# A change to a kernel

A Trainium2 kernel in raw Bass for eight cores. Each change is traced through the code before it is run; then its result is given, and at the end why.

## The inputs

The reference program's inputs, by name, type and shape, before any split over the cores:

~~~text
L0_attn_x: float32 [8, 2048, 1024]
L0_attn_Wqa: float32 [1024, 64]
L0_attn_Wqb: float32 [64, 1024]
L0_attn_Wkva: float32 [1024, 32]
L0_attn_Wkvb: float32 [32, 512]
L0_attn_Wout: float32 [1024, 1024]
L0_attn_bout: float32 [1024]
L0_ffn_wqkv: float32 [2, 1024, 1536]
L0_ffn_q_scale: float32 [2, 64]
L0_ffn_k_scale: float32 [2, 64]
L0_ffn_wo: float32 [2, 512, 1024]
L0_ffn_ln_g: float32 [2, 1024]
L0_ffn_ln_b: float32 [2, 1024]
L0_ffn_w1: float32 [2, 1024, 5460]
L0_ffn_b1: float32 [2, 5460]
L0_ffn_w2: float32 [2, 2730, 1024]
L0_ffn_b2: float32 [2, 1024]
L1_attn_Wq: float32 [1024, 1024]
L1_attn_Wk: float32 [1024, 1024]
L1_attn_Wv: float32 [1024, 1024]
L1_attn_proj: float32 [64, 256]
L1_attn_Wo: float32 [1024, 1024]
L1_attn_bo: float32 [1024]
L1_ffn_w1: float32 [4096, 1024]
L1_ffn_conv_w: float32 [4096, 1, 3]
L1_ffn_conv_b: float32 [4096]
L1_ffn_w2: float32 [1024, 4096]
~~~

## The kernel

This version passes the check below. Parts that the changes do not touch are left out, as marked.

~~~python
import contextlib
import numpy as np
import concourse.bass as bass
import concourse.mybir as mybir
from concourse.bass_utils import run_bass_kernel_spmd
F32 = mybir.dt.float32
BF16 = mybir.dt.float16
B16R = mybir.dt.bfloat16
I8 = mybir.dt.int8
AF = mybir.ActivationFunctionType
ALU = mybir.AluOpType
AX = mybir.AxisListType
MAGIC = 12582912.0
S = 2048
E = 1024
NCH = 8
SBUF_LO = 16512
# ... lines 18 to 45 left out
    fr = inv_freq[:, None] * pos[None, :]
    cos = np.cos(fr)
    sin = np.sin(fr)
# ... lines 49 to 58 left out
    half = np.arange(0, DH, 2, dtype=np.float64)
# ... lines 60 to 64 left out
    scale = base[:, None] ** power[None, :]
    scale = np.concatenate([scale, scale], 0)
# ... lines 67 to 69 left out
    t["xposAq"] = np.tile(8.0 * cosq * scale, (2, 1)).astype(np.float32)
    t["xposBq"] = np.tile(8.0 * sgn * sinq * scale, (2, 1)).astype(np.float32)
    t["xposAk"] = np.tile(cosq / scale, (2, 1)).astype(np.float32)
    t["xposBk"] = np.tile(sgn * sinq / scale, (2, 1)).astype(np.float32)
# ... lines 74 to 125 left out
    w["l0f_qs"] = _lstack([np.tile(qs[l], 2)[:, None].astype(np.float32) for l in range(2)])
    w["l0f_ks"] = _lstack([np.tile(ks[l], 2)[:, None].astype(np.float32) for l in range(2)])
    def _sw(vec):
        return np.concatenate([vec[32:], vec[:32]])
    w["l0f_qs_sw"] = _lstack([np.tile(_sw(qs[l]), 2)[:, None].astype(np.float32)
                              for l in range(2)])
    w["l0f_ks_sw"] = _lstack([np.tile(_sw(ks[l]), 2)[:, None].astype(np.float32)
                              for l in range(2)])
# ... lines 134 to 176 left out
class Prog:
    def __init__(self):
        nc = bass.Bass("TRN2", target_bir_lowering=False)
        self.nc = nc
        self.dr = {}
        for name, shape, dt in DRAM_SPECS:
            self.dr[name] = nc.dram_tensor(name, list(shape), dt, kind="ExternalInput").ap()
# ... lines 184 to 190 left out
        self.pA = nc.alloc_psum_tensor("pA", [128, 2048], F32)
        self.pB = nc.alloc_psum_tensor("pB", [128, 2048], F32)
# ... lines 193 to 203 left out
    def sb(self, name, cols, dt, off, rows=128):
        size = cols * mybir.dt.size(dt)
        assert off % 32 == 0 and off + size <= SBUF_HI, (name, off, size)
        return self.nc.alloc_sbuf_tensor_at(name, [rows, cols], dt, offset=off)
    def memory(self):
        off = SBUF_LO
# ... lines 210 to 219 left out
        self.c_blkb = take("c_blkb", 128, BF16)
# ... lines 221 to 227 left out
        self.bias = {}
# ... lines 229 to 232 left out
        self.off_sca = off
        self.SCa = take("SCa", S, BF16)
        self.SCb = take("SCb", S, BF16)
        self.SC1 = take("SC1", S, F32)
        self.SC2 = take("SC2", S, F32)
        self.off_sc3 = off
        self.SC3 = take("SC3", S, F32)
        self.SC4 = take("SC4", S, F32)
        self.off_row = off
# ... lines 242 to 248 left out
        R = lambda k: self.base + k
        sb = self.sb
# ... lines 251 to 259 left out
        self.qlat = self.SCb
# ... lines 261 to 274 left out
        self.aRS = [sb(f"aRS{i}", 512, F32, R(114688 + 2048 * i)) for i in range(2)]
        self.aMX = [sb(f"aMX{i}", 8, BF16, R(118784 + 32 * i)) for i in range(4)]
        self.wob = sb("wob", 8 * E, BF16, self.off_sca)
# ... lines 278 to 285 stand in the diff
        self.tabA = sb("tabA", S, F32, R(147712))
        self.tabB = self.SC4
        self.fATT = [sb(f"fATT{c}", S, BF16, R(33024 + 4096 * c)) for c in range(4)]
# ... lines 289 to 292 left out
        self.fwob = sb("fwob", 4 * E, BF16, self.off_row)
# ... lines 294 to 301 left out
        self.W1F = [sb(f"W1F{i}", 1408, BF16, self.off_sca + 2816 * i if i < 14 else R(147712 + 2816 * (i - 14)))
# ... lines 303 to 306 left out
        self.fres = [sb(f"fres{i}", 512, F32, self.off_row + 2048 * i) for i in range(4)]
# ... lines 308 to 317 left out
        self.cVT = [sb(f"cVT{t}", 1536, BF16, R(98304 + 3072 * t)) for t in range(16)]
# ... lines 319 to 363 left out
    def semaphores(self):
# ... lines 365 to 387 left out
        self.at_na = s("at_na")
        self.at_out = s("at_out")
# ... lines 390 to 408 stand in the diff
        self.c_wv = s("c_wv")
        self.c_z = s("c_z")
# ... lines 411 to 417 stand in the diff
        self.la_q = s("la_q")
        self.la_ka = s("la_ka")
# ... lines 420 to 463 left out
        self.h_x = [self.f[f"ff_in{i}"] for i in range(4)]
        self.h_x0 = 256
# ... lines 466 to 472 stand in the diff
        self.h_o = s("h_o")
    def join(self, e):
# ... lines 475 to 518 left out
    def vector_program(self, v):
        v.wait_ge(self.s_const, 9 * 16)
        for dst, src in ((self.c_onesmb, self.c_onesm), (self.c_blkb, self.c_blkf), (self.c_e0b, self.c_e0),
                         (self.c_id16, self.c_ident)):
            v.tensor_copy(dst[:], src[:]).then_inc(self.s_cast, 1)
# ... lines 524 to 646 left out
        for t, src in ((self.c_ident, "ident"), (self.c_ones, "ones_col"), (self.c_onesm, "ones_mat"),
                       (self.c_blkf, "blk_mat"), (self.c_e0, "e0_mat"), (self.c_bias, "cbias"),
                       (self.bias["l0a_bout"], "l0a_bout")):
# ... lines 650 to 695 left out
        for tt in range(16):
# ... lines 697 to 719 left out
        sc = (self.SCa, self.SCb)
# ... lines 721 to 733 left out
        sc = (self.SCa, self.SCb)
# ... lines 735 to 749 left out
        sc = (self.SCa, self.SCb)
# ... lines 751 to 778 left out
        for tt in range(16):
# ... lines 780 to 788 left out
        pA, pB = self.pA, self.pB
# ... lines 790 to 811 left out
        for tt in range(16):
# ... lines 813 to 817 left out
        pA, pB = self.pA, self.pB
# ... lines 819 to 834 left out
        for tt in range(16):
# ... lines 836 to 839 left out
    def aattn_pe(self, t):
        pA, pB = self.pA, self.pB
        units, groups = self.aunits(), self.agroups()
        maxima = {u[0]: u[6] for u in units if u[7]}
        for what, k in self.aorder(units, groups):
# ... lines 845 to 866 left out
            elif what == "st":
                n, h, qt, first, last, entries = groups[k]
                s0 = 512 * (k % 2)
# ... lines 870 to 891 left out
    def aattn_act(self, s):
# ... lines 893 to 903 left out
        for k, (n, h, qt, first, last, entries) in enumerate(groups):
            since = 0 if first else since + 1
            s0 = 512 * (k % 2)
# ... lines 907 to 910 left out
            s.activation(self.aPT[k % 4][:, 0:width], self.pB[:, s0:s0 + width], AF.Exp,
                         scale=0.125).then_inc(self.at_exp, 1)
# ... lines 913 to 915 left out
    def aattn_dve(self, v):
        pA, pB = self.pA, self.pB
        units, groups = self.aunits(), self.agroups()
        for what, k in self.aorder(units, groups):
            if what == "scores":
                n, h, b, c0, c1, col, count, last = units[k]
                s0 = 1024 * (k % 2)
# ... lines 923 to 953 left out
    def aout_pe(self, t):
        self.wmean_pe(t)
        t.wait_ge(self.ao_w, 16)
        for oc in range(8):
# ... lines 958 to 962 left out
            for c in range(NCH):
                for nb in range(4):
                    i = t.matmul(pt[:, 512 * nb:512 * (nb + 1)], self.wob[:, E * c + 128 * oc:E * c + 128 * (oc + 1)],
                                 self.aATT[c][:, 512 * nb:512 * (nb + 1)], start=(c == 0), stop=(c == NCH - 1))
            i.then_inc(self.ao_pe, 1)
    def aout_dve(self, v):
        self.wmean_dve(v)
        for oc in range(8):
            pt = self.pA if oc % 2 == 0 else self.pB
            v.wait_ge(self.tin_in[oc % 4], 80 + 16 * (oc // 4))
            x = self.X[oc]
            v.wait_ge(self.ao_pe, oc + 1)
# ... lines 975 to 983 stand in the diff
                q.dma_start(self.park_int[c], self.INT[c][:, 1:1 + S]).then_inc(self.fpk, 16)
            q.wait_ge(self.fpk, 128)
    def fx0_act(self, s, l):
        f = self.f
# ... lines 988 to 1136 stand in the diff
        f, b0 = self.f, self.f_before[l]
        pA, pB = self.pA, self.pB
        wins = self.fwindows()
        def scores(n, qs4):
# ... lines 1141 to 1144 left out
            s0 = 1024 * (k % 2)
            if k >= 2:
                t.wait_ge(f["sp_dve"], b0["sp_dve"] + k - 1)
            q = self.QF[h][:, 512 * w + 128 * qs4:512 * w + 128 * qs4 + 128]
            if w > 0:
                key = 512 * (w - 1) + 128 * qs4
                t.matmul(pA[:, s0:s0 + 512], q, self.KF[h][:, key:key + 512], start=True, stop=False)
                t.matmul(pA[:, s0:s0 + 128], self.c_id16[:], self.c_dn16[:], start=False, stop=True)
                t.matmul(pA[:, s0 + 512:s0 + 640], q, self.KF[h][:, key + 512:key + 640], start=True, stop=False)
                m = t.matmul(pA[:, s0 + 512:s0 + 640], self.c_id16[:], self.c_up16[:], start=False, stop=True)
            else:
                n1 = 128 * (qs4 + 1)
                t.matmul(pA[:, s0:s0 + n1], q, self.KF[h][:, 0:n1], start=True, stop=False)
                m = t.matmul(pA[:, s0 + n1 - 128:s0 + n1], self.c_id16[:], self.c_up16[:], start=False, stop=True)
            m.then_inc(f["sp_pe"], 1)
        def row(n):
            if n >= len(wins):
                return
            t.wait_ge(f["sp_dve"], b0["sp_dve"] + 4 * n + 4)
            if n >= 1:
                t.wait_ge(f["row"], b0["row"] + n)
# ... lines 1166 to 1168 left out
            m.then_inc(f["tp"], 1)
        def scores_t(n, g, kk):
            h, w = wins[n]
            c0 = 512 * (kk % 2)
            if g == 0:
                t.wait_ge(f["row"], b0["row"] + n + 1)
            if kk >= 2:
                t.wait_ge(f["fexp"], b0["fexp"] + kk - 1)
# ... lines 1177 to 1181 left out
            m.then_inc(f["fqk"], 1)
# ... lines 1183 to 1216 left out
    def fattn_act(self, s, l):
        f, b0 = self.f, self.f_before[l]
        pB = self.pB
# ... lines 1220 to 1230 left out
        for n, (h, w) in enumerate(wins):
            for g, grp in enumerate(self.fgroups(w)):
                c0 = 512 * (kk % 2)
# ... lines 1234 to 1243 left out
        f, b0 = self.f, self.f_before[l]
        pA, pB = self.pA, self.pB
# ... lines 1246 to 1262 left out
            v.tensor_copy(self.QF[h][64:65, 512 * w:512 * (w + 1)], pB[0:1, 1536:2048]).then_inc(f["row"], 1)
# ... lines 1264 to 1279 left out
            v.tensor_copy(self.fO[n % 2][:], pB[:, 1024:1536]).then_inc(f["fev"], 1)
    def fattn_pool(self, g, l):
        f, b0 = self.f, self.f_before[l]
# ... lines 1283 to 1289 left out
    def ffn_sp(self, q, l):
        f, b0 = self.f, self.f_before[l]
        dst = self.fstash(l)[1]
# ... lines 1293 to 1307 left out
    def ffn_pe(self, t, l):
        f, b0 = self.f, self.f_before[l]
        pA, pB = self.pA, self.pB
        t.wait_ge(f["w1f"], b0["w1f"] + 256)
        for tt in range(4):
# ... lines 1313 to 1333 left out
            for oc in range(8):
                n = 8 * tt + oc
                c0 = 512 * (oc % 2)
# ... lines 1337 to 1345 left out
    def ffn_act(self, s, l):
        f, b0 = self.f, self.f_before[l]
        bg = self.bias["l0f_b1g"]
        for tt in range(4):
            for j in range(22):
# ... lines 1351 to 1353 left out
                s.wait_ge(f["ff_g"], b0["ff_g"] + n + 1)
                if n >= 2:
                    s.wait_ge(f["ff_mul"], b0["ff_mul"] + n - 1)
                s.activation(self.fgl[n % 2][0:m, :], self.pA[0:m, col:col + 512], AF.Gelu,
                             bias=bg[0:m, 22 * l + j:22 * l + j + 1]).then_inc(f["ff_gelu"], 1)
            if l == 0:
                for oc in range(8):
                    n = 8 * tt + oc
                    s.wait_ge(f["ff_v"], b0["ff_v"] + n + 1)
                    s.copy(self.X0B[oc][:, 1 + 512 * tt:513 + 512 * tt], self.fout[n % 3][:]).then_inc(f["x0b"], 1)
    def ffn_dve(self, v, l):
        f, b0 = self.f, self.f_before[l]
        ba, b2 = self.bias["l0f_b1a"], self.bias["l0f_b2"]
        for tt in range(4):
            if tt >= 1:
                v.wait_ge(f["ff_o"], b0["ff_o"] + 8 * tt)
            for j in range(22):
# ... lines 1371 to 1373 left out
                v.wait_ge(f["ff_a"], b0["ff_a"] + n + 1)
                v.wait_ge(f["ff_gelu"], b0["ff_gelu"] + n + 1)
                v.scalar_tensor_tensor(self.GT[j][0:m, :], self.pA[0:m, col:col + 512],
                                       ba[0:m, 22 * l + j:22 * l + j + 1], self.fgl[n % 2][0:m, :], ALU.add,
                                       ALU.mult).then_inc(f["ff_mul"], 1)
            for oc in range(8):
                n = 8 * tt + oc
                c0 = 512 * (oc % 2)
                v.wait_ge(f["ff_o"], b0["ff_o"] + n + 1)
                v.wait_ge(f[f"ff_in{n % 4}"], b0[f"ff_in{n % 4}"] + 16 * (n // 4 + 1))
                if n >= 3:
                    v.wait_ge(f[f"ff_st{n % 3}"], b0[f"ff_st{n % 3}"] + 16 * (n // 3))
                    if l == 0:
                        v.wait_ge(f["x0b"], 8 + n - 2)
                v.scalar_tensor_tensor(self.fout[n % 3][:], self.pB[:, c0:c0 + 512], b2[:, 8 * l + oc:8 * l + oc + 1],
                                       self.fres[n % 4][:], ALU.add, ALU.add).then_inc(f["ff_v"], 1)
    def fin_sp(self, q):
        for c in range(NCH):
            q.dma_start(self.X[c][:], self.park_main[c]).then_inc(self.fin_x, 16)
        for c in range(NCH):
            if c >= 2:
                q.wait_ge(self.fin_v, c - 1)
            q.dma_start(self.FIN[c % 2][:], self.park_int[c]).then_inc(self.fin_f[c % 2], 16)
        q.wait_ge(self.fin_x, 128)
# ... lines 1398 to 1404 stand in the diff
            pt = self.pA if oc % 2 == 0 else self.pB
            v.wait_ge(self.tin_in[oc % 4], 112 + 16 * (oc // 4))
            x = self.X[oc]
            v.wait_ge(self.ao_pe, 8 + oc + 1)
            v.scalar_tensor_tensor(x[:], pt[:], self.bias["l1a_bo"][:, oc:oc + 1], x[:], ALU.add,
                                   ALU.add).then_inc(self.ao_v, 1)
    def fgroups(self, w):
# ... lines 1412 to 1417 left out
        if w > 0:
            g[2].append((1, 256, 0, 256, 384, up))
            g.append([(3, 0, 0, 512, 384, up)])
            g.append([(2, 0, 0, 384, 256, up), (0, 384, 0, 128, 384, up)])
        return g
    def aunits(self):
        out = []
        count = 0
        for n in range(64):
            h, qt = n // 4, n % 4
            for b in range(4 * qt, 4 * qt + 4):
                width = 128 * (b + 1)
                for half in range(2 if width > 1024 else 1):
                    c0, c1 = 1024 * half, min(width, 1024 * (half + 1))
# ... lines 1432 to 1446 left out
    def aorder(self, units, groups):
# ... lines 1448 to 1457 left out
        for k in range(-2, len(groups)):
            before = done
            while u < len(units) and cols < ahead[k + 2] + 9216:
                n, h, b, c0, c1, col, count, last = units[u]
# ... lines 1462 to 1474 left out
    def fpre_pool(self, g, l):
        f = self.f
        dr = self.dr
        g.dma_start(self.fwob[:].rearrange("p (c n) -> p c n", c=4),
                    dr["l0f_wo"][l].rearrange("(c p) n -> p c n", p=128)).then_inc(f["wob"], 16)
        for i in range(16):
            src = dr["l0f_w1a" if i < 8 else "l0f_w1g"][l]
# ... lines 1482 to 1486 left out
        at, n = {}, 0
# ... lines 1488 to 1492 left out
        for what, k in order:
# ... lines 1494 to 1499 left out
    def fwl_sp(self, q, l):
        f, b0 = self.f, self.f_before[l]
        src, dst = self.fstash(l)
        order, at = self.fsteps()
# ... lines 1504 to 1519 left out
        f, b0 = self.f, self.f_before[l]
        order, at = self.fsteps()
# ... lines 1522 to 1532 left out
        f, b0 = self.f, self.f_before[l]
        pA, pB = self.pA, self.pB
        order, at = self.fsteps()
# ... lines 1536 to 1546 left out
        def sums(k):
            s0 = 1024 * (k % 2)
            if k >= 2:
                t.wait_ge(f["wl_v"], b0["wl_v"] + at["var", k - 2])
            for half in range(2):
                for x, c0, e in ((self.x16, s0, 1), (self.sq16, s0 + 512, 2)):
                    t.wait_ge(f["wl_c"], b0["wl_c"] + 4 * k + 2 * half + e)
                    for c in range(4 * half, 4 * half + 4):
                        m = t.matmul(pB[:, c0:c0 + 512], self.c_onesmb[:], x[:, 512 * c:512 * (c + 1)],
                                     start=(c == 0), stop=(c == 7))
            m.then_inc(f["wl_s"], 1)
# ... lines 1558 to 1567 left out
        f, b0 = self.f, self.f_before[l]
        order, at = self.fsteps()
# ... lines 1570 to 1605 left out
        f, b0 = self.f, self.f_before[l]
        pA, pB = self.pA, self.pB
        order, at = self.fsteps()
        sem, n0 = f["wl_v"], b0["wl_v"]
        bc = lambda x: x[:].rearrange("p (o t) -> p o t", o=1).to_broadcast([128, 4, 512])
        four = lambda x: x[:].rearrange("p (c t) -> p c t", c=4)
        for what, k in order:
# ... lines 1613 to 1652 left out
        w2 = self.dr["l0f_w2"][l]
# ... lines 1654 to 1663 left out
        buf, src = self.wsum_piece(k, c)
        s.dma_start(buf, src).then_inc(self.ws_in[c % 2], 16)
    def wsum_act(self, s, k, c):
        buf, src = self.wsum_piece(k, c)
# ... lines 1668 to 1677 left out
        for k, col in enumerate((self.scol1, self.scol2)):
# ... lines 1679 to 1681 left out
        for col in (self.scol1, self.scol2):
# ... lines 1683 to 1692 left out
        dr = self.dr
# ... lines 1694 to 1697 left out
        for dst, nm in ((self.wqbn, "l0a_Wqb_n"), (self.wqbs, "l0a_Wqb_s"), (self.wkbn, "l0a_Wkvb_k_n"),
                        (self.wkbs, "l0a_Wkvb_k_s"), (self.wkbv, "l0a_Wkvb_v")):
# ... lines 1700 to 1705 left out
        at, n = {}, 0
# ... lines 1707 to 1714 left out
        for what, k in order:
# ... lines 1716 to 1727 left out
        order, at = self.xsteps()
# ... lines 1729 to 1750 left out
        pA, pB = self.pA, self.pB
        order, at = self.xsteps()
        def sums(k):
            s0 = 1024 * (k % 2)
            if k >= 2:
                t.wait_ge(self.x_v, at["var", k - 2])
            for x, c0, e in ((self.xb16, s0, 1), (self.xsq16, s0 + 512, 2)):
                t.wait_ge(self.x_c, 2 * k + e)
                for c in range(8):
                    m = t.matmul(pA[:, c0:c0 + 512], self.c_onesmb[:], x[:, 512 * c:512 * (c + 1)],
                                 start=(c == 0), stop=(c == 7))
            m.then_inc(self.x_s, 1)
# ... lines 1763 to 1777 left out
        pA, pB = self.pA, self.pB
        order, at = self.xsteps()
# ... lines 1780 to 1782 left out
        for what, k in order:
# ... lines 1784 to 1838 left out
        order, at = self.xsteps()
        bc = lambda x: x[:].rearrange("p (o t) -> p o t", o=1).to_broadcast([128, 2, 512])
        n = 0
        for what, k in (("dev", 0), ("dev", 1), ("round", 0), ("dev", 2), ("round", 1), ("dev", 3), ("round", 2),
                        ("round", 3)):
# ... lines 1844 to 1859 left out
        for hc in range(32):
# ... lines 1861 to 1871 left out
        for hc in range(32):
# ... lines 1873 to 1884 left out
    def gate_act(self, s):
# ... lines 1886 to 1894 left out
        for hc in range(32):
# ... lines 1896 to 1898 left out
            s.activation(self.TAP[hc % 2][:], self.H[hc % 2][:, 0:S], AF.Identity, scale=self.convw[:, hc:hc + 1],
                         bias=cb[:, hc:hc + 1]).then_inc(self.g_a, 1)
# ... lines 1901 to 1924 left out
        for hc in range(32):
# ... lines 1926 to 1941 left out
        pA, pB = self.pA, self.pB
        for nb in range(4):
# ... lines 1944 to 1954 left out
        for nb in range(4):
# ... lines 1956 to 1964 left out
        for dst, c0 in ((self.DGS, 16), (self.DGI, 0)):
# ... lines 1966 to 1974 left out
    def down_sp(self, q):
        def conv(m):
            qu, j = m // 8, m % 8
# ... lines 1978 to 1980 left out
        def residual(n):
            qu, oc = n // 8, n % 8
            q.dma_start(self.xres[n % 4][:], self.park_main[oc][:, 512 * qu:512 * (qu + 1)]).then_inc(self.h_x[n % 4], 16)
# ... lines 1984 to 1987 left out
        for m in range(40):
# ... lines 1989 to 1992 left out
            if n >= 0:
                qu, oc = n // 8, n % 8
                q.wait_ge(self.h_o, n + 1)
                q.dma_start(self.y_out[128 * oc:128 * (oc + 1), 512 * qu:512 * (qu + 1)],
# ... lines 1997 to 2000 left out
            q.wait_ge(self.h_st[i], self.h_st0[i] + 16 * ((34 - i) // 3))
    def down_act(self, s):
# ... lines 2003 to 2009 stand in the diff
        def rounded(m):
            qu, j = m // 8, m % 8
            x = self.SL[m % 2]
# ... lines 2013 to 2020 stand in the diff
                            ALU.add).then_inc(self.h_q, 1)
        for m in range(8):
            rounded(m)
        for n in range(32):
            if n + 8 < 32:
                rounded(n + 8)
            qu = n // 8
            b = n % 8
            pt, c0 = (self.pA, 512 * b) if b < 4 else (self.pB, 512 * (b - 4))
# ... lines 2030 to 2032 left out
            v.scalar_tensor_tensor(self.yo[n % 3][:], pt[:, c0:c0 + 512], iw, self.INV2BC[:, 512 * qu:512 * (qu + 1)],
                                   ALU.mult, ALU.mult).then_inc(self.h_e, 1)
    def down_pool(self, g):
        for n in range(32):
            g.wait_ge(self.h_e, n + 1)
            g.wait_ge(self.h_x[n % 4], self.h_x0 + 16 * (n // 4 + 1))
            g.tensor_tensor(self.yo[n % 3][:], self.yo[n % 3][:], self.xres[n % 4][:], ALU.add).then_inc(self.h_o, 1)
    def down_pe(self, t):
        t.wait_ge(self.g_w2, 32)
        for n in range(32):
            qu, oc = n // 8, n % 8
            pt, c0 = (self.pA, 512 * oc) if oc < 4 else (self.pB, 512 * (oc - 4))
            if n >= 8:
# ... lines 2046 to 2052 stand in the diff
    def unpark_sp(self, q, n0):
        for c in range(NCH):
# ... lines 2055 to 2059 left out
    def aload_pool(self, g):
        g.dma_start(self.wob[:].rearrange("p (c n) -> p c n", c=8),
                    self.dr["l0a_Wout"].rearrange("(c p) n -> p c n", p=128)).then_inc(self.ao_w, 16)
    def aout_sp(self, q):
        self.unpark_sp(q, 64)
    def ternary_sp(self, q, k0, k1):
# ... lines 2066 to 2069 left out
        def load(k):
            q.dma_start(self.wstg[k % 3][:], piece(self.dr["l1f_w1"], self.dr["l1f_w2"], k)).then_inc(self.wq_in[k % 3], 16)
# ... lines 2072 to 2082 left out
    def ternary_act(self, s, k):
        x = self.wstg[k % 3]
        col = self.scol1 if k < 32 else self.scol2
        s.wait_ge(self.wq_in[k % 3], 16 * (k // 3 + 1))
        s.activation(x[:], x[:], AF.Identity, scale=col[:, 0:1], bias=self.c_bias[:, 1:2]).then_inc(self.wq_a, 1)
# ... lines 2088 to 2091 left out
    def ternary_pool(self, g, k):
# ... lines 2093 to 2095 left out
        g.tensor_scalar(self.wout[k % 2][:], self.wstg[k % 3][:], -MAGIC, None, ALU.add).then_inc(self.wq_g, 1)
    def cload_pool(self, g):
        g.memset(self.PD[:], 0.0).then_inc(self.c_z, 1)
        for dst, nm, sem in ((self.WQ, "l1a_Wq", self.c_wq), (self.WK, "l1a_Wk", self.c_wk)):
            g.dma_start(dst[:].rearrange("p (c n) -> p c n", c=8),
                        self.dr[nm].rearrange("(c p) n -> p c n", p=128)).then_inc(sem, 16)
        g.wait_ge(self.c_z, 1)
        g.dma_start(self.PD[0:64, 0:256], self.dr["l1a_proj"]).then_inc(self.c_prj, 16)
        g.dma_start(self.PD[64:128, 256:512], self.dr["l1a_proj"]).then_inc(self.c_prj, 16)
    def cqkv_pool(self, g):
        g.dma_start(self.WV[:].rearrange("p (c n) -> p c n", c=8),
                    self.dr["l1a_Wv"].rearrange("(c p) n -> p c n", p=128)).then_inc(self.c_wv, 16)
        for k in range(40):
# ... lines 2109 to 2115 stand in the diff
            w = self.WQ if k < 8 else self.WK
            pt = self.pA if k % 2 == 0 else self.pB
# ... lines 2118 to 2143 left out
    def cqkv_dve(self, v):
# ... lines 2145 to 2150 left out
        for k in range(32):
            tt, half = k // 2, k % 2
            pt, col = (self.pA, 512 * (k % 8)) if k % 8 < 4 else (self.pB, 512 * (k % 8 - 4))
            dst = self.cVT[tt][:, 768 * half:768 * (half + 1)].rearrange("p (g c) -> p g c", c=64)
            src = pt[:, col:col + 512].rearrange("p (g c) -> p g c", c=64)
            v.wait_ge(self.c_pe, 17 + k)
            v.tensor_copy(dst[:, 0::3, :], src[:, 0::2, :]).then_inc(self.c_pv, 1)
            v.tensor_copy(dst[:, 2::3, :], src[:, 1::2, :]).then_inc(self.c_pv, 1)
# ... lines 2159 to 2174 left out
    def clin_pe(self, t):
        pA, pB = self.pA, self.pB
# ... lines 2177 to 2188 left out
        for s in self.lsteps():
# ... lines 2190 to 2204 left out
            if 0 <= w < 64:
# ... lines 2206 to 2209 left out
                for j in range(2):
                    c0 = 1024 * half + 512 * j
# ... lines 2212 to 2245 left out
    def clin_act(self, s_):
        pA, pB = self.pA, self.pB
        s = s_
        for n in self.lsteps():
            if n >= 12 and (n - 12) % 8 == 0 and n < 76:
# ... lines 2251 to 2254 left out
                for hd in range(2):
                    dst = self.KVZ[p % 2][:, 512 * hd:512 * (hd + 1)].rearrange("p (f c) -> p f c", c=64)
# ... lines 2257 to 2278 left out
        p, half = w // 8, w // 4 % 2
# ... lines 2280 to 2287 left out
        pA, pB = self.pA, self.pB
# ... lines 2289 to 2319 left out
    def cout_pool(self, g):
        g.dma_start(self.WO[:].rearrange("p (c n) -> p c n", c=8),
                    self.dr["l1a_Wo"].rearrange("(c p) n -> p c n", p=128)).then_inc(self.c_wq, 16)
    def cout_pe(self, t):
        t.wait_ge(self.c_wq, 32)
        for oc in range(8):
# ... lines 2326 to 2328 left out
            for c in range(NCH):
                for nb in range(4):
# ... lines 2331 to 2336 stand in the diff
        _PROG_CACHE[0] = Prog()
    return _PROG_CACHE[0]
def kernel(**inputs):
# ... lines 2340 to 2344 left out
    for core in range(8):
        m = {}
        for name, shape, dt in DRAM_SPECS:
            if name == "x_in":
                m[name] = x[core]
            elif name in tabs:
# ... lines 2351 to 2353 left out
        in_maps.append(m)
# ... lines 2355 to 2357 left out
~~~

## The check

Each version is built for the chip and then run in the instruction-level simulator with its race detector on. The run must end, and the outputs must be finite and agree with the reference within bounds. A version can fail by a data race, a semaphore race, a deadlock, NaN or inf, wrong values, a read of memory that it has not written, or a refusal by the build. The simulator fills memory that was never written with NaN and refuses most reads of bytes that still belong to an earlier tile.

## Change 1, to the kernel above

~~~diff
--- before.py
+++ after.py
@@ -278,8 +278,12 @@
         self.INT = [sb(f"INT{c}", 2052, F32, R(65536 + 8224 * c)) for c in n8]
         self.X0B = [sb(f"X0B{c}", 2052, BF16, R(4128 * c)) for c in n8]
         self.XLD = sb("XLD", S, F32, R(65536))
-        self.wst = [sb(f"wst{i}", 2048, F32, R(33024 + 8192 * i)) for i in range(2)]
-        self.wsb = [sb(f"wsb{i}", 2048, BF16, R(49408 + 4096 * i)) for i in range(2)]
+        self.wqkv = sb("wqkv", 8 * 1536, BF16, R(33024))
+        self.qraw = [sb(f"qraw{i}", E, F32, self.off_sca + 4096 * i) for i in range(3)]
+        self.qswp = [sb(f"qswp{i}", E, F32, self.off_sca + 12288 + 4096 * i) for i in range(2)]
+        self.qnrm = [sb(f"qnrm{i}", E, F32, self.off_sca + 20480 + 4096 * i) for i in range(3)]
+        self.qsq = sb("qsq", E, BF16, self.off_row)
+        self.qrot = [sb(f"qrot{i}", E, BF16, self.off_row + 2048 + 2048 * i) for i in range(3)]
         self.QF = [sb(f"QF{h}", S, BF16, R(57600 + 4096 * h), rows=128) for h in range(8)]
         self.KF = [sb(f"KF{h}", S, BF16, R(90368 + 4096 * h), rows=128) for h in range(8)]
         self.fVT = [sb(f"fVT{t}", 768, BF16, R(123136 + 1536 * t)) for t in range(16)]
@@ -390,19 +394,20 @@
         self.ao_w = s("ao_w")
         self.ao_pe = s("ao_pe")
         self.ao_v = s("ao_v")
-        one = dict(x0b=8, wq0=48, wq1=48, wqc0=3, wqc1=3, qk_pe=8, nrm_pe=8, qk_act=32, qk_dve=40, qk_sw=512,
-                   qk_add=8, tab=64, v_pe=32, v_cp=64, v_one=40, sp_pe=128, sp_dve=128, tp=32, fqk=144,
-                   fexp=144, fpv=144, fna=64, ff_a=88, ff_g=88, ff_gelu=88, ff_mul=88, ff_o=32, ff_v=32, row=32,
-                   fev=32, fat=32, wob=16, w1f=256, w1s=80, w1t=176, w2=64, xin=64, xst=64, wl_pe=32, wl_v=63,
-                   wl_c=16, wl_s=4, wl_r=8, wl_g=4, wl_n=32, ff_in0=128, ff_in1=128, ff_in2=128, ff_in3=128,
-                   ff_st0=176, ff_st1=176, ff_st2=160)
+        one = dict(x0b=8, v_one=40, sp_pe=128, sp_dve=128, tp=32, fqk=144, fexp=144, fpv=144, fna=64, ff_a=88,
+                   ff_g=88, ff_gelu=88, ff_mul=88, ff_o=32, ff_v=32, row=32, fev=32, fat=32, wob=16, w1f=256,
+                   w1s=80, w1t=176, w2=64, xin=64, xst=64, wl_pe=32, wl_v=63, wl_c=16, wl_s=4, wl_r=8, wl_g=4,
+                   wl_n=32, ff_in0=128, ff_in1=128, ff_in2=128, ff_in3=128, ff_st0=176, ff_st1=176, ff_st2=160,
+                   wqq=16, wqr=16, q_pe=16, n_pe=16, q_act=64, q_dve=64, q_add=16, sw0=512, sw1=512, tq0=192,
+                   tq1=160, tq2=160, tab0=64, tab1=64, v_pe=16, v_cp=32)
         self.f = {n: s(n) for n in one}
         self.f_before = [{n: 0 for n in one}, one]
         self.x0z = s("x0z")
         self.fpk = s("fpk")
         self.wl_z = s("wl_z")
         self.fin_x = s("fin_x")
-        self.fin_f = [s("fin_f0"), s("fin_f1")]
+        self.fin_f = [self.f["tq0"], self.f["tq1"]]
+        self.fin_f0 = [2 * one["tq0"], 2 * one["tq1"]]
         self.fin_v = s("fin_v")
         self.c_wq = s("c_wq")
         self.c_wk = s("c_wk")
@@ -411,7 +416,6 @@
         self.c_pe = s("c_pe")
         self.c_ev = s("c_ev")
         self.c_ea = s("c_ea")
-        self.c_one = s("c_one")
         self.c_prj = s("c_prj")
         self.c_pv = s("c_pv")
         self.la_k = s("la_k")
@@ -466,7 +470,6 @@
         self.h_st = [self.f[f"ff_st{i}"] for i in range(3)]
         self.h_st0 = [2 * one[f"ff_st{i}"] for i in range(3)]
         self.h_a = s("h_a")
-        self.h_m = s("h_m")
         self.h_q = s("h_q")
         self.h_pe = s("h_pe")
         self.h_e = s("h_e")
@@ -975,9 +978,14 @@
             v.scalar_tensor_tensor(x[:], pt[:], self.bias["l0a_bout"][:, oc:oc + 1], x[:], ALU.add,
                                    ALU.add).then_inc(self.ao_v, 1)
     def fx0_pool(self, g, l):
+        f = self.f
         if l == 0:
             for c in range(NCH):
                 g.memset(self.X0B[c][:, 0:1], 0.0).then_inc(self.x0z, 1)
+        dst = self.wqkv[:].rearrange("p (c n) -> p c n", c=8)
+        src = self.dr["l0f_wqkv"][l].rearrange("(c p) n -> p c n", p=128)
+        g.dma_start(dst[:, :, 0:512], src[:, :, 0:512]).then_inc(f["wqq"], 16)
+        g.dma_start(dst[:, :, 512:1536], src[:, :, 512:1536]).then_inc(f["wqr"], 16)
     def fx0_sp(self, q, l):
         if l == 0:
             for c in range(NCH):
@@ -988,149 +996,6 @@
         if l == 0:
             for c in range(NCH):
                 s.copy(self.X0B[c][:, 1:1 + S], self.INT[c][:, 1:1 + S]).then_inc(f["x0b"], 1)
-    def fqkv_sp(self, q, l):
-        f, b0, dr = self.f, self.f_before[l], self.dr
-        wv = dr["l0f_wqkv"][l].rearrange("(c p) n -> p c n", p=128)
-        def weights(b):
-            i = b % 2
-            if b >= 2:
-                q.wait_ge(f[f"wqc{i}"], b0[f"wqc{i}"] + b // 2)
-            q.dma_start(self.wst[i][:].rearrange("p (c n) -> p c n", c=8),
-                        wv[:, :, 256 * b:256 * (b + 1)]).then_inc(f[f"wq{i}"], 16)
-        weights(0)
-        weights(1)
-        for ch in range(8):
-            if ch % 4 == 0:
-                a, b = ("xposAq", "xposBq") if ch == 0 else ("xposAk", "xposBk")
-                if ch == 4:
-                    q.wait_ge(f["qk_dve"], b0["qk_dve"] + 20)
-                q.dma_start(self.tabA[:], dr[a]).then_inc(f["tab"], 16)
-                q.dma_start(self.tabB[:], dr[b]).then_inc(f["tab"], 16)
-            q.wait_ge(f["qk_act"], b0["qk_act"] + 4 * ch + 1)
-            if ch >= 1:
-                q.wait_ge(f["qk_add"], b0["qk_add"] + ch)
-            for to, fr in ((0, 32), (32, 0), (64, 96), (96, 64)):
-                q.dma_start(self.SC3[to:to + 32, :], self.SC2[fr:fr + 32, :]).then_inc(f["qk_sw"], 16)
-            q.wait_ge(f["qk_sw"], b0["qk_sw"] + 64 * (ch + 1))
-            if ch % 2 == 1 and ch // 2 + 2 < 6:
-                weights(ch // 2 + 2)
-        q.wait_ge(f["tab"], b0["tab"] + 64)
-    def fqkv_pool(self, g, l):
-        f, b0 = self.f, self.f_before[l]
-        for tt in range(16):
-            g.memset(self.fVT[tt][:].rearrange("p (g c) -> p g c", c=192)[:, :, 64:128], 1.0).then_inc(f["v_one"], 1)
-        g.wait_ge(f["v_one"], b0["v_one"] + 16)
-        for h in range(8):
-            g.memset(self.QF[h][64:128, :], 0.0).then_inc(f["v_one"], 1)
-            g.memset(self.KF[h][64:128, :], 0.0).then_inc(f["v_one"], 1)
-        for h in range(8):
-            g.wait_ge(f["v_one"], b0["v_one"] + 32 + h)
-            g.memset(self.KF[h][64:65, :], 1.0).then_inc(f["v_one"], 1)
-        g.wait_ge(f["v_one"], b0["v_one"] + 40)
-        for ch in range(8):
-            g.wait_ge(f["qk_dve"], b0["qk_dve"] + 5 * ch + 3)
-            g.tensor_tensor(self.SCb[:], self.SC2[:], self.SC3[:], ALU.add).then_inc(f["qk_add"], 1)
-    def fqkv_pe(self, t, l):
-        f, b0 = self.f, self.f_before[l]
-        pA, pB = self.pA, self.pB
-        for ch in range(8):
-            b = ch // 2
-            i = b % 2
-            pQ, pN = (pA, pB) if ch % 2 == 0 else (pB, pA)
-            if ch % 2 == 0:
-                t.wait_ge(f[f"wqc{i}"], b0[f"wqc{i}"] + b // 2 + 1)
-            if ch >= 1:
-                t.wait_ge(f["qk_dve"], b0["qk_dve"] + 5 * (ch - 1) + 1)
-            for c in range(NCH):
-                off = 1 if c < 4 else 0
-                w0 = 256 * c + 128 * (ch % 2)
-                for nb in range(4):
-                    m = t.matmul(pQ[:, 512 * nb:512 * (nb + 1)], self.wsb[i][:, w0:w0 + 128],
-                                 self.X0B[c][:, off + 512 * nb:off + 512 * nb + 512],
-                                 start=(c == 0), stop=(c == NCH - 1))
-            m.then_inc(f["qk_pe"], 1)
-            t.wait_ge(f["qk_act"], b0["qk_act"] + 4 * ch + 2)
-            for nb in range(4):
-                m = t.matmul(pN[:, 512 * nb:512 * (nb + 1)], self.c_blkb[:],
-                             self.SCa[:, 512 * nb:512 * (nb + 1)], start=True, stop=True)
-            m.then_inc(f["nrm_pe"], 1)
-        t.wait_ge(f["qk_dve"], b0["qk_dve"] + 36)
-        for half in range(2):
-            t.wait_ge(f[f"wqc{half}"], b0[f"wqc{half}"] + 3)
-            for tt in range(16):
-                k = 16 * half + tt
-                col = 512 * (tt % 4)
-                if k >= 4:
-                    t.wait_ge(f["v_cp"], b0["v_cp"] + 2 * (k - 3))
-                for c in range(NCH):
-                    off = 1 if c < 4 else 0
-                    m = t.matmul(pA[:, col:col + 256], self.X0B[c][:, off + 128 * tt:off + 128 * tt + 128],
-                                 self.wsb[half][:, 256 * c:256 * (c + 1)], start=(c == 0), stop=(c == NCH - 1))
-                m.then_inc(f["v_pe"], 1)
-    def fqkv_act(self, s, l):
-        f, b0 = self.f, self.f_before[l]
-        def weights(b):
-            s.wait_ge(f["wq0"], b0["wq0"] + 16 * (b // 2 + 1))
-            if b >= 2:
-                s.wait_ge(f["qk_pe"], b0["qk_pe"] + 2 * (b - 1))
-            s.copy(self.wsb[0][:], self.wst[0][:]).then_inc(f["wqc0"], 1)
-        weights(0)
-        for ch in range(8):
-            pQ = self.pA if ch % 2 == 0 else self.pB
-            if ch == 3:
-                weights(2)
-            s.wait_ge(f["qk_pe"], b0["qk_pe"] + ch + 1)
-            if ch >= 1:
-                s.wait_ge(f["qk_add"], b0["qk_add"] + ch)
-                s.wait_ge(f["nrm_pe"], b0["nrm_pe"] + ch)
-            s.copy(self.SC2[:], pQ[:]).then_inc(f["qk_act"], 1)
-            s.activation(self.SCa[:], pQ[:], AF.Square).then_inc(f["qk_act"], 1)
-            s.wait_ge(f["qk_dve"], b0["qk_dve"] + 5 * ch + 1)
-            s.activation(self.SC1[:], self.SC1[:], AF.Ln).then_inc(f["qk_act"], 1)
-            s.wait_ge(f["qk_act"], b0["qk_act"] + 4 * ch + 3)
-            s.activation(self.SC1[:], self.SC1[:], AF.Exp, scale=-0.5).then_inc(f["qk_act"], 1)
-        weights(4)
-    def fqkv_dve(self, v, l):
-        f, b0 = self.f, self.f_before[l]
-        def weights(b):
-            v.wait_ge(f["wq1"], b0["wq1"] + 16 * (b // 2 + 1))
-            if b >= 3:
-                v.wait_ge(f["qk_pe"], b0["qk_pe"] + 2 * (b - 1))
-            v.tensor_copy(self.wsb[1][:], self.wst[1][:]).then_inc(f["wqc1"], 1)
-        weights(1)
-        for ch in range(8):
-            pN = self.pB if ch % 2 == 0 else self.pA
-            q = ch < 4
-            sc = self.bias["l0f_qs" if q else "l0f_ks"]
-            sw = self.bias["l0f_qs_sw" if q else "l0f_ks_sw"]
-            out = self.QF[2 * ch:2 * ch + 2] if q else self.KF[2 * ch - 8:2 * ch - 6]
-            if ch == 5:
-                weights(3)
-            v.wait_ge(f["nrm_pe"], b0["nrm_pe"] + ch + 1)
-            if ch >= 1:
-                v.wait_ge(f["qk_dve"], b0["qk_dve"] + 5 * ch)
-            v.tensor_scalar(self.SC1[:], pN[:], 5.4e-20, None, ALU.max).then_inc(f["qk_dve"], 1)
-            v.wait_ge(f["qk_sw"], b0["qk_sw"] + 64 * (ch + 1))
-            v.wait_ge(f["tab"], b0["tab"] + (32 if q else 64))
-            v.scalar_tensor_tensor(self.SC2[:], self.SC2[:], sc[:, l:l + 1], self.tabA[:], ALU.mult,
-                                   ALU.mult).then_inc(f["qk_dve"], 1)
-            v.scalar_tensor_tensor(self.SC3[:], self.SC3[:], sw[:, l:l + 1], self.tabB[:], ALU.mult,
-                                   ALU.mult).then_inc(f["qk_dve"], 1)
-            v.wait_ge(f["qk_add"], b0["qk_add"] + ch + 1)
-            v.wait_ge(f["qk_act"], b0["qk_act"] + 4 * ch + 4)
-            for half in range(2):
-                v.tensor_tensor(out[half][0:64, :], self.SCb[64 * half:64 * (half + 1), :],
-                                self.SC1[64 * half:64 * (half + 1), :], ALU.mult).then_inc(f["qk_dve"], 1)
-        weights(5)
-        v.wait_ge(f["v_one"], b0["v_one"] + 40)
-        for half in range(2):
-            for tt in range(16):
-                col = 512 * (tt % 4)
-                v.wait_ge(f["v_pe"], b0["v_pe"] + 16 * half + tt + 1)
-                v.tensor_copy(self.fVT[tt][:, 384 * half:384 * (half + 1)].rearrange("p (g c) -> p g c", c=64)[:, 0::3, :],
-                              self.pA[:, col:col + 256].rearrange("p (g c) -> p g c", c=64)[:, 0::2, :]).then_inc(f["v_cp"], 1)
-                v.tensor_copy(self.fVT[tt][:, 384 * half:384 * (half + 1)].rearrange("p (g c) -> p g c", c=64)[:, 2::3, :],
-                              self.pA[:, col:col + 256].rearrange("p (g c) -> p g c", c=64)[:, 1::2, :]).then_inc(f["v_cp"], 1)
     def fwindows(self):
         return [(h, w) for h in range(8) for w in range(4)]
     def fattn_pe(self, t, l):
@@ -1398,7 +1263,7 @@
     def fin_dve(self, v):
         v.wait_ge(self.fin_x, 128)
         for c in range(NCH):
-            v.wait_ge(self.fin_f[c % 2], 16 * (c // 2 + 1))
+            v.wait_ge(self.fin_f[c % 2], self.fin_f0[c % 2] + 16 * (c // 2 + 1))
             v.tensor_tensor(self.X[c][:], self.X[c][:], self.FIN[c % 2][:], ALU.add).then_inc(self.fin_v, 1)
     def cout_dve(self, v):
         for oc in range(8):
@@ -2003,7 +1868,7 @@
         for m in range(32):
             s.wait_ge(self.h_in[m % 4], self.h_in0 + 16 * (m // 4 + 1))
             if m >= 2:
-                s.wait_ge(self.h_q, m - 1)
+                s.wait_ge(self.h_q, 2 * m - 2)
             s.activation(self.SL[m % 2][:], self.CI[m % 4][:], AF.Silu).then_inc(self.h_a, 1)
     def down_dve(self, v):
         iw = self.scol2[:, 1:2]
@@ -2013,8 +1878,8 @@
             x4 = x[:].rearrange("p (h t) -> p h t", h=4)
             v.wait_ge(self.h_a, m + 1)
             v.tensor_tensor(x4, x4, self.SCL2BC[:, 512 * qu:512 * (qu + 1)].rearrange("p (o t) -> p o t", o=1)
-                            .to_broadcast([128, 4, 512]), ALU.mult).then_inc(self.h_m, 1)
-            v.wait_ge(self.h_m, m + 1)
+                            .to_broadcast([128, 4, 512]), ALU.mult).then_inc(self.h_q, 1)
+            v.wait_ge(self.h_q, 2 * m + 1)
             if qu >= 2 and j == 0:
                 v.wait_ge(self.h_pe, 8 * (qu - 1))
             v.tensor_scalar(self.SQ[qu % 2][:, 2048 * j:2048 * (j + 1)], x[:], MAGIC, -MAGIC, ALU.add,
@@ -2046,7 +1911,7 @@
                 t.wait_ge(self.h_e, n - 7)
             for hc in range(32):
                 if oc == 0 and hc % 4 == 0:
-                    t.wait_ge(self.h_q, 8 * qu + hc // 4 + 1)
+                    t.wait_ge(self.h_q, 2 * (8 * qu + hc // 4 + 1))
                 m = t.matmul(pt[:, c0:c0 + 512], self.W2Q[hc][:, 128 * oc:128 * (oc + 1)],
                              self.SQ[qu % 2][:, 512 * hc:512 * (hc + 1)], start=(hc == 0), stop=(hc == 31))
             m.then_inc(self.h_pe, 1)
@@ -2109,7 +1974,7 @@
             self.ternary_pool(g, k)
         g.wait_ge(self.c_pe, 16)
         for tt in range(16):
-            g.memset(self.cVT[tt][:].rearrange("p (g c) -> p g c", c=192)[:, :, 64:128], 1.0).then_inc(self.c_one, 1)
+            g.memset(self.cVT[tt][:].rearrange("p (g c) -> p g c", c=192)[:, :, 64:128], 1.0)
     def cqkv_pe(self, t):
         for k in range(16):
             oc = k % 8
@@ -2331,6 +2196,176 @@
                     i = t.matmul(pt[:, 512 * nb:512 * (nb + 1)], self.WO[:, E * c + 128 * oc:E * c + 128 * (oc + 1)],
                                  self.cATT[c][:, 512 * nb:512 * (nb + 1)], start=(c == 0), stop=(c == NCH - 1))
             i.then_inc(self.ao_pe, 1)
+    def fqsteps(self):
+        act, dve = [], []
+        for u in range(16):
+            act += [("raw", u), ("sq", u)]
+            if u >= 1:
+                act += [("ln", u - 1), ("exp", u - 1)]
+        act += [("ln", 15), ("exp", 15)]
+        for u in range(18):
+            if u < 16:
+                dve.append(("max", u))
+            if 1 <= u < 17:
+                dve += [("cos", u - 1), ("sin", u - 1)]
+            if u >= 2:
+                dve.append(("mul", u - 2))
+        return act, dve, {x: n + 1 for n, x in enumerate(act)}, {x: n + 1 for n, x in enumerate(dve)}
+    def fqkv_sp(self, q, l):
+        f, b0 = self.f, self.f_before[l]
+        act, dve, na, nd = self.fqsteps()
+        def tables(n):
+            a, b = ("xposAq", "xposBq") if n < 2 else ("xposAk", "xposBk")
+            i = n % 2
+            for dst, src in ((self.tabA, a), (self.tabB, b)):
+                q.dma_start(dst[:, 1024 * i:1024 * (i + 1)],
+                            self.dr[src][:, 1024 * i:1024 * (i + 1)]).then_inc(f[f"tab{i}"], 16)
+        def heads(u):
+            w, half, ch = u // 8, u // 4 % 2, u % 4
+            out = (self.QF, self.KF)[w]
+            i = u % 3
+            q.wait_ge(f["q_dve"], b0["q_dve"] + nd["mul", u])
+            for k in range(2):
+                q.dma_start(out[2 * ch + k][0:64, 1024 * half:1024 * (half + 1)],
+                            self.qrot[i][64 * k:64 * (k + 1), :]).then_inc(f[f"tq{i}"], 16)
+        tables(0)
+        tables(1)
+        for u in range(16):
+            i = u % 3
+            q.wait_ge(f["q_act"], b0["q_act"] + na["raw", u])
+            if u >= 2:
+                q.wait_ge(f["q_add"], b0["q_add"] + u - 1)
+            for to, fr in ((0, 32), (32, 0), (64, 96), (96, 64)):
+                q.dma_start(self.qswp[u % 2][to:to + 32, :],
+                            self.qraw[i][fr:fr + 32, :]).then_inc(f[f"sw{u % 2}"], 16)
+            if u in (6, 10):
+                q.wait_ge(f["q_dve"], b0["q_dve"] + nd["sin", u - 3])
+                tables(u // 4 + 1)
+            if u >= 3:
+                heads(u - 3)
+        for u in (13, 14, 15):
+            heads(u)
+        for i in range(3):
+            q.wait_ge(f[f"tq{i}"], b0[f"tq{i}"] + 32 * ((18 - i) // 3))
+    def fqkv_pool(self, g, l):
+        f, b0 = self.f, self.f_before[l]
+        act, dve, na, nd = self.fqsteps()
+        heads = self.QF + self.KF
+        for u in range(16):
+            i = u % 3
+            if u >= 1:
+                g.wait_ge(f["q_add"], b0["q_add"] + u)
+            g.memset(heads[u][64:128, :], 0.0).then_inc(f["v_one"], 1)
+            g.wait_ge(f["v_one"], b0["v_one"] + u + 1)
+            g.wait_ge(f["q_dve"], b0["q_dve"] + nd["sin", u])
+            if u >= 3:
+                g.wait_ge(f[f"tq{i}"], b0[f"tq{i}"] + 32 * (u // 3))
+            g.tensor_tensor(self.qrot[i][:], self.qraw[i][:], self.qswp[u % 2][:], ALU.add).then_inc(f["q_add"], 1)
+        g.wait_ge(f["q_add"], b0["q_add"] + 16)
+        for h in range(8):
+            g.memset(self.KF[h][64:65, :], 1.0).then_inc(f["v_one"], 1)
+        g.wait_ge(f["v_one"], b0["v_one"] + 24)
+        for tt in range(16):
+            g.memset(self.fVT[tt][:].rearrange("p (g c) -> p g c", c=192)[:, :, 64:128], 1.0).then_inc(f["v_one"], 1)
+    def fqkv_pe(self, t, l):
+        f, b0 = self.f, self.f_before[l]
+        pA, pB = self.pA, self.pB
+        act, dve, na, nd = self.fqsteps()
+        def sums(u):
+            s0 = 1024 * (u % 2)
+            t.wait_ge(f["q_act"], b0["q_act"] + na["sq", u])
+            if u >= 2:
+                t.wait_ge(f["q_dve"], b0["q_dve"] + nd["max", u - 2])
+            for nb in range(2):
+                m = t.matmul(pB[:, s0 + 512 * nb:s0 + 512 * (nb + 1)], self.c_blkb[:],
+                             self.qsq[:, 512 * nb:512 * (nb + 1)], start=True, stop=True)
+            m.then_inc(f["n_pe"], 1)
+        for u in range(16):
+            w, half, ch = u // 8, u // 4 % 2, u % 4
+            s0 = 1024 * (u % 2)
+            if u == 0:
+                t.wait_ge(f["wqq"], b0["wqq"] + 16)
+            if u == 8:
+                t.wait_ge(f["wqr"], b0["wqr"] + 16)
+            if u >= 2:
+                t.wait_ge(f["q_act"], b0["q_act"] + na["sq", u - 2])
+            for c in range(NCH):
+                off = 1024 * half + (1 if c < 4 else 0)
+                w0 = 1536 * c + 512 * w + 128 * ch
+                for nb in range(2):
+                    m = t.matmul(pA[:, s0 + 512 * nb:s0 + 512 * (nb + 1)], self.wqkv[:, w0:w0 + 128],
+                                 self.X0B[c][:, off + 512 * nb:off + 512 * nb + 512],
+                                 start=(c == 0), stop=(c == NCH - 1))
+            m.then_inc(f["q_pe"], 1)
+            if u >= 1:
+                sums(u - 1)
+        sums(15)
+        for tt in range(16):
+            c0 = 512 * (tt % 4)
+            if tt < 4:
+                t.wait_ge(f["q_act"], b0["q_act"] + na["sq", 14 + tt // 2])
+            else:
+                t.wait_ge(f["v_cp"], b0["v_cp"] + 2 * (tt - 3))
+            for c in range(NCH):
+                off = 128 * tt + (1 if c < 4 else 0)
+                m = t.matmul(pA[:, c0:c0 + 512], self.X0B[c][:, off:off + 128],
+                             self.wqkv[:, 1536 * c + 1024:1536 * c + 1536], start=(c == 0), stop=(c == NCH - 1))
+            m.then_inc(f["v_pe"], 1)
+    def fqkv_act(self, s, l):
+        f, b0 = self.f, self.f_before[l]
+        act, dve, na, nd = self.fqsteps()
+        for n, (what, u) in enumerate(act):
+            x = self.qnrm[u % 3]
+            pQ = self.pA[:, 1024 * (u % 2):1024 * (u % 2 + 1)]
+            if what == "raw":
+                s.wait_ge(f["q_pe"], b0["q_pe"] + u + 1)
+                if u >= 3:
+                    s.wait_ge(f["q_add"], b0["q_add"] + u - 2)
+                i = s.copy(self.qraw[u % 3][:], pQ)
+            elif what == "sq":
+                if u >= 1:
+                    s.wait_ge(f["n_pe"], b0["n_pe"] + u)
+                i = s.activation(self.qsq[:], pQ, AF.Square)
+            elif what == "ln":
+                s.wait_ge(f["q_dve"], b0["q_dve"] + nd["max", u])
+                i = s.activation(x[:], x[:], AF.Ln)
+            else:
+                s.wait_ge(f["q_act"], b0["q_act"] + n)
+                i = s.activation(x[:], x[:], AF.Exp, scale=-0.5)
+            i.then_inc(f["q_act"], 1)
+        for tt in range(16):
+            c0 = 512 * (tt % 4)
+            dst = self.fVT[tt][:].rearrange("p (g c) -> p g c", c=64)
+            src = self.pA[:, c0:c0 + 512].rearrange("p (g c) -> p g c", c=64)
+            s.wait_ge(f["v_pe"], b0["v_pe"] + tt + 1)
+            s.copy(dst[:, 0::3, :], src[:, 0::2, :]).then_inc(f["v_cp"], 1)
+            s.copy(dst[:, 2::3, :], src[:, 1::2, :]).then_inc(f["v_cp"], 1)
+    def fqkv_dve(self, v, l):
+        f, b0 = self.f, self.f_before[l]
+        act, dve, na, nd = self.fqsteps()
+        for n, (what, u) in enumerate(dve):
+            w, half, i = u // 8, u // 4 % 2, u % 3
+            x = self.qnrm[u % 3]
+            sc = self.bias[("l0f_qs", "l0f_ks")[w]][:, l:l + 1]
+            sw = self.bias[("l0f_qs_sw", "l0f_ks_sw")[w]][:, l:l + 1]
+            if what == "max":
+                v.wait_ge(f["n_pe"], b0["n_pe"] + u + 1)
+                if u >= 3:
+                    v.wait_ge(f["q_dve"], b0["q_dve"] + nd["mul", u - 3])
+                m = v.tensor_scalar(x[:], self.pB[:, 1024 * (u % 2):1024 * (u % 2 + 1)], 5.4e-20, None, ALU.max)
+            elif what == "cos":
+                v.wait_ge(f[f"sw{u % 2}"], b0[f"sw{u % 2}"] + 64 * (u // 2 + 1))
+                v.wait_ge(f[f"tab{half}"], b0[f"tab{half}"] + 32 * (w + 1))
+                m = v.scalar_tensor_tensor(self.qraw[i][:], self.qraw[i][:], sc,
+                                           self.tabA[:, 1024 * half:1024 * (half + 1)], ALU.mult, ALU.mult)
+            elif what == "sin":
+                m = v.scalar_tensor_tensor(self.qswp[u % 2][:], self.qswp[u % 2][:], sw,
+                                           self.tabB[:, 1024 * half:1024 * (half + 1)], ALU.mult, ALU.mult)
+            else:
+                v.wait_ge(f["q_add"], b0["q_add"] + u + 1)
+                v.wait_ge(f["q_act"], b0["q_act"] + na["exp", u])
+                m = v.tensor_tensor(self.qrot[i][:], self.qrot[i][:], x[:], ALU.mult)
+            m.then_inc(f["q_dve"], 1)
 _PROG_CACHE = {}
 def get_prog():
     if 0 not in _PROG_CACHE:
~~~

### Trace

1. Hunks in order.
- Memory: `wst`/`wsb` become `wqkv` at R(33024); `qraw`, `qswp`, `qnrm` sit at `off_sca`, `qsq` and `qrot` at `off_row`.
- Semaphores: the `one` counts are rewritten; `fin_f` reuses `tq0`/`tq1`; `c_one` and `h_m` go.
- `fx0_pool` issues the `wqkv` loads. The old `fqkv_*` is deleted.
- `fin_dve` waits from `fin_f0`. The `down_*` functions count both DVE steps on `h_q`.
- The `cVT` memset loses its increment.
- A new `fqkv_*` runs 16 units of 1024 columns: pA holds products, pB holds norm sums, then V goes through pA.

2. Bytes. `wqkv` is 8*1536*2 = 24576, so R(33024) to R(57600), where `QF` starts. From `off_sca`: `qraw` 0–12288, `qswp` 12288–20480, `qnrm` 20480–32768. SC4, which is `tabB`, starts at 4096+4096+3*8192 = 32768. From `off_row`: `qsq` 0–2048, `qrot` 2048–8192, the extent that `fwob` and `fres` already use. Nothing overlaps inside the phase.

3. Can `fwob` arrive while `qsq` or `qrot` is live? `fpre_pool` issues it on the Pool queue just ahead of the `W1F` loads, which target `off_sca` and R(147712), also scratch of the old `fqkv`. The call order and `join` are left out. Nothing printed puts `fpre_pool` inside `fqkv`.

4. `wqkv` load. The old route was F32 `wst` copied to fp16 `wsb`, so this is a casting DMA. The Trainium skill's DMA page ties casts to GpSimd, and `g.dma_start` is that queue. Each load gives 16 on its own semaphore; PE waits `wqq` before u=0 and `wqr` before u=8. Columns 0:512 serve w=0; 512:1536 serve K and V. Is R(33024)–R(57600) free during fx0? INT starts at R(65536) and X0B ends at R(33024). Earlier owners are separated by phase lines that are left out, for l=1 as well, where `fx0_pool` used to do nothing. `fqkv_pe` has no `x0b` wait, so at l=1 some phase barrier must lie between `ffn` and `fqkv`; its exact place is not printed. This stays a small residue.

5. Counts per layer. `q_act`: 16*4 = 64. `q_dve`: 16+32+16 = 64. `sw0`, `sw1`: 8*64 = 512. `tq0`: units 0,3,...,15, 6*32 = 192; `tq1`, `tq2`: 160. `tab0`, `tab1`: 64. `v_one`: 16+8+16 = 40. `v_pe` 16, `v_cp` 32. All equal `one`, so the l=1 bases hold. The final SP waits `32 * ((18 - i) // 3)` give 192, 160, 160. Semaphores in total: `one` loses 11 names and gains 14, while four others go, so one fewer.

6. First trips. PE runs main 0, main 1, sums(0). ACT runs raw0, sq0, raw1, then sq1 needs `n_pe` 1. sums(0) needs sq0 only, and main 1 needs no ACT. DVE max0 follows, then ln0 and exp0. SP swaps 0 after raw0; cos0 waits `sw0` 64 and `tab0` 32; add0 waits sin0; mul0, in DVE iteration 2, waits `q_add` 1 and exp0, which precedes raw2 on ACT. No cycle.

7. Middle trip, u=6. ACT raw6 needs `q_add` 4, which is add3. That needs sin3 in DVE iteration 4, after max4, hence sums(4), which needs sq4 and max2. sums(4) follows main 5, which needs sq3. All of these precede raw6. SP at u=6 waits `q_add` 5, swaps, waits sin3, loads `tables(2)`, then heads(3) waits mul3 in DVE iteration 5. That iteration needs max5 and swap 4, already issued. Pool add6 waits `tq0` 64, heads 0 and 3; heads(3) needs only mul3. At the tail, mul15 in iteration 17 needs exp15 and add15; add15 needs `tq0` 160, heads(12), issued by SP at u=15. The chain closes.

8. Buffer reuse. raw u overwrites `qraw[u%3]` after add u-3, which follows cos, which waited for the whole swap. Swap u overwrites `qswp[u%2]` after `q_add` u-1, that is add u-2. `qsq` is rewritten after `n_pe` u, sums(u-1). max u waits for mul u-3. `qrot[i]` is rewritten only after both head DMAs of unit u-3: for u=3, `tq0` 32. `tables(2)` overwrites half 0 after sin3, its last w=0 user; `tables(3)` overwrites half 1 after sin7.

9. Could one DMA increment stand in for another? The skill's DMA page warns that two transfers in flight on one semaphore can satisfy a partial wait. Unit u+2's swaps start after add u, hence after cos u passed `sw`. Unit u+3's heads follow mul u+3, hence add u+3, whose `tq` wait consumed unit u. Every wait takes the full total then outstanding. `fin_f` starts after both layers' SP `tq` waits, at 384 and 320, matching `fin_f0`.

10. PSUM. Main u uses pA banks 0–1 or 2–3 and waits `sq` u-2; ACT alone reads pA and sq follows raw. Sums use pB halves and wait max u-2, the reader. In V, tt 0,1 wait sq14, tt 2,3 wait sq15, and tt=4 waits `v_cp` 2. tt=15 waits 24, both copies of tile 11 in the same bank. Each output is one 512-column bank with its own start and stop, so neither a PSUM bank collision nor a lost accumulation group appears.

11. Operands and same-engine order. exp waits `q_act` n, where n counts ln. cos and sin touch different tiles. DVE inputs all start at partition 0; the old shift across partitions is now a DMA. GpSimd reads only SBUF. The `KF` ones memset follows the zero memsets through `v_one` u+1, on which Pool waits.

12. V copies: does ACT racing the ones memset matter, with the old `v_one` 40 wait gone? ACT writes 64-column groups 0,3,6,9 and 2,5,8,11; Pool writes 1,4,7,10. The bytes are disjoint. Head order is kept: h1 in group 2, h2 in group 3. Pool's last memsets now have no reader wait in the phase, so they rest on `join`, which is left out; the final `v_cp` increments had no printed wait before either.

13. Values. Columns 512w+128ch, offset 1024*half plus the token shift, and tables by half match the old chunks. The epsilon, the fp16 squares and the rotated sum before scaling are kept. `QF`/`KF` rows 0:64 come from both halves, rows 64:128 from memsets, and `QF` row 64 from `row`.

14. `down`: DVE adds to `h_q` at 2m+1 then 2m+2. ACT's `2 * m - 2` is round m-2 finished; PE's `2 * (8 * qu + hc // 4 + 1)` is round m finished. `c_one` loses only its increment; `cVT` ones and value copies occupy different groups, and no printed line waited on it.

15. Weighing: no printed fault was found. The riskiest new access is the early `wqkv` write in `fx0_pool`, closed for its reader by the `wqq`/`wqr` waits and for earlier owners only by phase barriers not shown. Next is the swap reading `qraw`, closed by the `sw` wait before cos. A pass is expected.

Verdict before the run: it passes the check (chance of passing: 82 in 100).

### Result

The version passed the check. It also gave the right result on a Trainium2 chip.

## Why change 1 passed

A near version failed with a data race:

~~~text
RaceCondition: Serialization hazard (Pool instruction with Q7 core 4 writing SBUF partitions 64-79 then Pool instruction with Q7 core 0 writing SBUF partitions 64-79): the earlier instruction is Pool instruction #128 and engine Pool is only synchronized with Pool instructions through #127 when the current instruction issues; two Q7 cores both reading, or both writing, the same 16 SBUF partitions at the same time can corrupt data and hang the Pool engine (seen on trn2 hardware). Make the Pool engine wait for the earlier instruction's completion before it issues the current one.
Earlier instruction:
[cut]
~~~

From that version to this one (the hunks that bear on the fault; 5 others are left out):

~~~diff
--- before.py
+++ after.py
@@ -2253,4 +2254,6 @@
         for u in range(16):
             i = u % 3
+            if u >= 1:
+                g.wait_ge(f["q_add"], b0["q_add"] + u)
             g.memset(heads[u][64:128, :], 0.0).then_inc(f["v_one"], 1)
             g.wait_ge(f["v_one"], b0["v_one"] + u + 1)
@@ -2258,5 +2261,5 @@
             if u >= 3:
                 g.wait_ge(f[f"tq{i}"], b0[f"tq{i}"] + 32 * (u // 3))
-            g.tensor_tensor(self.qrot[i][:], self.qraw[i][:], self.qswp[i][:], ALU.add).then_inc(f["q_add"], 1)
+            g.tensor_tensor(self.qrot[i][:], self.qraw[i][:], self.qswp[u % 2][:], ALU.add).then_inc(f["q_add"], 1)
         g.wait_ge(f["q_add"], b0["q_add"] + 16)
         for h in range(8):
~~~

The place most easily broken is the mix of start partitions on the Pool engine. `g.tensor_tensor(self.qrot[i][:], ...)` starts at partition 0, so Q7 core 4 writes partitions 64-79. The next trip's `g.memset(heads[u][64:128, :], 0.0)` starts at partition 64, so core 0 writes those same partitions, in a different buffer. The rule comes from the message: two cores writing one 16-partition group at the same time can corrupt data and hang the engine. The Trainium skill's GPSIMD page adds that consecutive Pool instructions are no barrier between cores.

`g.wait_ge(f["q_add"], b0["q_add"] + u)` holds memset u until add u-1 is complete. The near version lacked that wait and went straight from the add to the memset. Its pair is likely add 0 (#128) followed by memset 1: memset 0 had been awaited through `v_one`, which agrees with "through #127". The message's instruction text is cut.

The other switches of start partition inside `fqkv_pool` are closed by `v_one` u+1 before add u, `q_add` 16 before the `KF` ones, and `v_one` 24 before the `fVT` memsets; the first two of these waits are printed for the near version as well. The other changed line printed in that diff concerns the rotation of `qswp`, not this pair. The chip run of the passing version was right; no chip run of the near version is shown.

The trace in hindsight. The forecast was right. Steps 5 to 10 decided it: counts of 64, 512, 192 and 160, the u=6 trip and the PSUM reuse all recount as stated.

Step 11 came nearest the real risk but followed Pool order only from the zero memsets to the `KF` ones, through `v_one`. It never asked which Q7 cores serve add u-1 and memset u, so the `q_add` wait before the memset went unnamed.

Steps 3, 4 and 12 rested on left-out phase lines. The pass settles, for the simulator, their doubts about `fwob`, the early `wqkv` write and the last `fVT` memsets.

To carry over. When Pool compute instructions with different start partitions follow each other, map each operand's 16-partition groups to Q7 cores counted from its own start, and require a completion wait or an explicit drain wherever two different cores both read, or both write, one group, even in different buffers.
